# Paged grouped-query attention block with mixing, LoRA, rotary embedding and residual

A Trainium2 kernel in Tile, and a series of changes to it. Each change is traced through the code, then its result is given.

The kernel runs a slot plan: `at` files a call under a slot number and a list name, and `slot(i)` runs the lists of one slot, starting with "fetch" and "pool". `First` mixes and projects the 16 token tiles, `Turn` transposes cached pages into `kT_dram`, and `Block` and `Norm` project, normalise and rotate queries and keys into `qk_dram`. A step is one token tile in one of two head groups; its four `Unit`s take KG = 4 slots each and load pages, form scores, apply the softmax and multiply by the values. A last stage multiplies the results in `o_dram` by the output weights. Semaphores and slot releases are drawn from the accesses in the order in which the calls trace them, so a call must run after the calls that write what it reads.

## The inputs

The reference program's inputs, by name, type and shape:

~~~text
x: float32 [64, 32, 512]
itok_B_0_15: int32 [64]
itok_B_6_15: int32 [64]
itok_Bx16_0_63: int32 [64, 16]
itok_B_207_1644: int32 [64]
L0_cond_weights: float32 [16, 32, 32]
L1_cond_base_weight: float32 [512, 512]
L1_cond_base_bias: float32 [512]
L1_cond_lora_A_w: float32 [32, 16, 512]
L1_cond_lora_B_w: float32 [32, 512, 16]
L2_cond_Wq: float32 [4096, 512]
L2_cond_Wk: float32 [1024, 512]
L2_cond_Wv: float32 [1024, 512]
L2_cond_Wo: float32 [512, 4096]
L2_cond_q_norm_w: float32 [128]
L2_cond_k_norm_w: float32 [128]
L2_cond_k_cache: float32 [64, 32, 8, 128]
L2_cond_v_cache: float32 [64, 32, 8, 128]
L3_cond_weights: float32 [16, 32, 32]
~~~

## The kernel

This version passes the check below. Parts that the changes do not touch are left out, as marked.

~~~python
import math
from contextlib import ExitStack
import numpy as np
import concourse.bass as bass
import concourse.tile as tile
from concourse import mybir
from concourse._compat import with_exitstack
from concourse.masks import make_identity
F32 = mybir.dt.float32
I32 = mybir.dt.int32
AF = mybir.ActivationFunctionType
ALU = mybir.AluOpType
AX = mybir.AxisListType
PSUM = bass.MemoryType.PSUM
DRAM = bass.MemoryType.DRAM
SP = mybir.EngineType.SP
ENGINES = {
    mybir.EngineType.PE,
    mybir.EngineType.DVE,
    mybir.EngineType.Activation,
    mybir.EngineType.Pool,
    SP,
}
P = 128
B, S, HID = 64, 32, 512
NT = B * S // P
NB = P // S
NC = HID // P
D = 128
HK, REP = 8, 4
NPAIR = HK // 2
NG = 2
KG = HK // NG
L = 512
LA = L + S
PAGES, PSIZE = 64, 32
NPP = L // PSIZE
RANK = 16
THETA = 10000.0
EPS = 1e-6
SCALE = 1.0 / math.sqrt(D)
ROOT = math.sqrt(D)
BIG = 1e30
CUT = 9 * PSIZE
TWO_PI = 2.0 * math.pi
TWO_PI_HI = 6.28125
TWO_PI_LO = TWO_PI - TWO_PI_HI
PI_BELOW = 3.1415925
ROUND = 12582912.0
I_COND, I_ADAPT, I_POS, I_SEQ, I_TABLE = 0, NT, 2 * NT, 3 * NT, 3 * NT + B
N_INT = I_TABLE + B * NC
# ... lines 52 to 71 left out
):
    nc = tc.nc
    def across(ap, n):
        return bass.AP(tensor=ap.tensor, offset=ap.offset, ap=[[0, P], [1, n]])
    def gather(dst, table, index):
        nc.gpsimd.indirect_dma_start(
            out=dst,
            out_offset=None,
            in_=table,
            in_offset=bass.IndirectOffsetOnAxis(ap=index, axis=0),
        )
    const = ctx.enter_context(tc.tile_pool(name="const", bufs=1))
    dram = ctx.enter_context(tc.tile_pool(name="dram", bufs=1, space=DRAM))
    wpool = ctx.enter_context(tc.tile_pool(name="weights", bufs=1))
    small = ctx.enter_context(tc.tile_pool(name="small", bufs=4))
    ints_sb = wpool.tile([P, I_TABLE], I32, name="ints_sb", tag="w10")
    nc.sync.dma_start(out=ints_sb, in_=ints[:, :I_TABLE])
    table = const.tile([P, N_INT - I_TABLE], I32, name="table")
    ident = const.tile([P, P], F32, name="ident")
    make_identity(nc, ident)
    def same_batch(pool):
        same = pool.tile([P, P], F32, name="same")
        nc.gpsimd.memset(same, 0.0)
        for j in range(NB):
            nc.gpsimd.memset(same[j * S : (j + 1) * S, j * S : (j + 1) * S], 1.0)
        return same
    lane = const.tile([P, 1], I32, name="lane")
    nc.gpsimd.iota(lane, pattern=[[0, 1]], base=0, channel_multiplier=1)
    def lanes(name, n):
        i = const.tile([P, 1], I32, name=f"{name}_i")
        f = const.tile([P, 1], F32, name=f"{name}_f")
        nc.vector.tensor_scalar(i, lane, n - 1, None, ALU.bitwise_and)
        nc.vector.tensor_copy(f, i)
        return f
    lane32_f, lane16_f = lanes("lane32", S), lanes("lane16", RANK)
    def rows_of(pool, name, source, n, size, lanes, times=1.0, first=0.0, tag=None):
        i = pool.tile([P, n], I32, name=name, tag=tag or name)
        for c in range(0, n, 64):
            m = min(n - c, 64)
            f = small.tile([P, 64], F32, name=f"{name}_f", tag="rows_f", bufs=1)
# ... lines 112 to 119 left out
    minus_half = const.tile([P, 1], F32, name="minus_half")
    nc.gpsimd.memset(minus_half, -0.5)
    seq_f = const.tile([P, B], F32, name="seq_f")
    key_f = const.tile([P, LA], F32, name="key_f")
    def channel_diagonal(pool, same, table, t):
        rows = pool.tile([P, S], F32, name="mix_rows", bufs=2)
        gather(rows, table, cond_rows[:, t : t + 1])
        diag = pool.tile([P, NB, S], F32, name="mix_diag", bufs=4)
# ... lines 128 to 135 left out
    def load_kv_weights(g, kind, i, queue=nc.sync):
        if i == 0:
            w_sb[kind] = wpool.tile(
# ... lines 139 to 144 left out
    def load_q_weights(g, k, i, queue=nc.sync):
        if i == 0:
            w_sb["q", k] = wpool.tile([P, NC, REP * D], F32, name=f"wq{g}_{k}", tag=f"w{2 + k}")
        part = slice(i * NC // 2, (i + 1) * NC // 2)
        queue.dma_start(out=w_sb["q", k][:, part], in_=wq[KG * g + k][:, part])
    def load_o_weights(k, i, queue=nc.sync):
        if i == 0:
            tag = f"w{(1, 0, 2, 3, 4, 5, 6, 7)[k]}"
            w_sb["o", k] = wpool.tile([P, REP, HID], F32, name=f"wo{k}", tag=tag)
        part = slice(i * REP // 2, (i + 1) * REP // 2)
        queue.dma_start(out=w_sb["o", k][:, part], in_=wo[k][:, part])
    x_dram = [dram.tile([P, HID], F32, name=f"x_{t}") for t in range(NT)]
    xT_dram = [dram.tile([P, NC, P], F32, name=f"xT_{t}") for t in range(NT)]
    xS_dram = [dram.tile([P, 2, NC, P], F32, name=f"xS_{p}") for p in range(NT // 2)]
    rot_dram = [dram.tile([P, 2, 2, D], F32, name=f"rot_{t}") for t in range(NT)]
    kT_dram = [dram.tile([PAGES, D, KG * PSIZE], F32, name=f"kT_{g}") for g in range(NG)]
    v_dram = [dram.tile([PAGES * PSIZE, KG * D], F32, name=f"v_{g}") for g in range(NG)]
    vn_dram = [
        [dram.tile([P, KG * D], F32, name=f"vn_{g}_{t}") for t in range(NT)] for g in range(NG)
    ]
    qk_dram = [
        [dram.tile([NB, D, (1 + KG) * P], F32, name=f"qk_{g}_{t}") for t in range(NT)]
        for g in range(NG)
    ]
    o_dram = [
        [dram.tile([P, KG * REP, P], F32, name=f"o_{g}_{t}") for t in range(NT)] for g in range(NG)
    ]
    with ExitStack() as l2:
        proj = ExitStack()
        proj_pool = proj.enter_context(tc.tile_pool(name="proj", bufs=1, side="right"))
        first = ExitStack()
        first_pool = first.enter_context(tc.tile_pool(name="first", bufs=1, side="right"))
        start = ExitStack()
        start_pool = start.enter_context(tc.tile_pool(name="start", bufs=1, side="right"))
        ps_s = l2.enter_context(tc.tile_pool(name="ps_s", bufs=1, space=PSUM))
        ps_t = l2.enter_context(tc.tile_pool(name="ps_t", bufs=1, space=PSUM))
        ps_m = l2.enter_context(tc.tile_pool(name="ps_m", bufs=1, space=PSUM))
        ps_a = first.enter_context(tc.tile_pool(name="ps_a", bufs=1, space=PSUM))
        room = {}
        LAG = 2
        VLAG = LAG + 1
        SLOTS = NB * KG
# ... lines 187 to 189 left out
        class Turn:
            def __init__(self, g, c, pool, bufs):
                self.g, self.c, self.pool, self.bufs = g, c, pool, bufs
                self.first = 2 * g * PAGES * PSIZE + c * P
                self.rows = pool.tile([P, 2, 2 * D], F32, name="page_rows", bufs=bufs)
                nc.sync.dma_start(out=self.rows, in_=self.cached(0))
            def cached(self, what):
                return bass.AP(
                    tensor=kv_cache.tensor,
                    offset=kv_cache.offset + self.first * 4 * D + what * 2 * D,
                    ap=[[4 * D, P], [PAGES * PSIZE * 4 * D, 2], [1, 2 * D]],
                )
            def turn(self):
                if self.g:
                    self.ps = ps_t.tile([P, HID], F32, name="pageT_ps", tag="t")
                else:
                    self.ps = ps_s.tile([P, 2 * HID], F32, name="s_ps")
# ... lines 207 to 212 left out
            def keep(self):
                self.turned = self.rows.rearrange("d i f -> d (i f)").rearrange(
                    "d (p k s) -> d p k s", p=4, k=KG
                )
                nc.scalar.copy(
                    self.turned, self.ps[:, :HID].rearrange("d (k p s) -> d p k s", k=KG, p=4)
                )
            def store(self):
                c = self.c
                nc.sync.dma_start(
                    out=v_dram[self.g][c * P : (c + 1) * P, :].rearrange("k (i f) -> k i f", i=2),
                    in_=self.cached(1),
                )
                nc.sync.dma_start(
                    out=kT_dram[self.g][4 * c : 4 * c + 4].rearrange("p d f -> d p f"),
                    in_=self.turned.rearrange("d p k s -> d p (k s)"),
                )
        norm_w = {}
        def angles():
            raw_of = {}
            for name, src in (("q", q_norm), ("k", k_norm)):
                raw_of[name] = start_pool.tile([P, 2, D // 2], F32, name=f"{name}_raw")
# ... lines 235 to 237 left out
            freq = start_pool.tile([P, D // 2], F32, name="freq")
            nc.sync.dma_start(out=freq, in_=across(inv_freq, D // 2))
            yield
            pos = start_pool.tile([P, NT], F32, name="pos")
# ... lines 242 to 245 left out
            trig = w_sb["trig"] = wpool.tile([P, 2, NT, D // 2], F32, name="trig", tag="w8")
            first_two = wpool.tile([P, 2, NT, D // 2], F32, name="angles", tag="w6")
            last_two = wpool.tile([P, 2, n], F32, name="rests", tag="w7")
# ... lines 249 to 258 left out
            def wrap(bound, op, by):
                nc.vector.tensor_scalar(turns, rest, bound, by, op, ALU.mult)
                yield
                nc.vector.tensor_tensor(rest, rest, turns, ALU.add)
                yield
            def sine(i):
                nc.vector.tensor_scalar(clipped, rest, PI_BELOW, -PI_BELOW, ALU.min, ALU.max)
                nc.scalar.activation(trig[:, i].rearrange("p t f -> p (t f)"), clipped, AF.Sin)
# ... lines 267 to 284 left out
            for name, scale in (("q", -SCALE * ROOT), ("k", ROOT)):
                raw = raw_of[name]
                for what in ("cos", "sin"):
                    norm_w[name, what] = start_pool.tile(
# ... lines 289 to 294 left out
        def rotary(t):
# ... lines 296 to 298 left out
            else:
                rot = start_pool.tile([P, 2, 2, D], F32, name="rot", bufs=2)
# ... lines 301 to 311 left out
        def rotary_tile(pair, kind, i):
            if kind == "q":
                return proj_pool.tile([P, 2, D], F32, name=f"rot_q{i}")
            if i == 0:
                pair.rot_k = proj_pool.tile([P, 2, 2, D], F32, name="rot_k")
            return pair.rot_k[:, i]
        def store_rotary(t):
            rot = pair_of[0].steps[t].rot if t < 2 else rot_of.pop(t)
            for i, kind in enumerate("qk"):
                nc.sync.dma_start(out=rot_dram[t][:, i], in_=rot[kind])
        class First:
            def __init__(self, t):
                self.t = t
            def load(self):
                t = self.t
                self.x = first_pool.tile([P, HID], F32, name="x_sb", bufs=4)
                nc.sync.dma_start(out=self.x, in_=x[t * P : (t + 1) * P, :])
            def fetch(self):
                self.rows = first_pool.tile([P, S], F32, name="mix_rows", bufs=2)
                gather(self.rows, w0, cond_rows[:, self.t : self.t + 1])
                if self.t:
                    self.fetch_b()
            def fetch_b(self):
                if self.t % 2 == 0:
                    at = slice(self.t // 2, self.t // 2 + 1)
                    lora["b"] = first_pool.tile([P, HID], F32, name="b_rows", bufs=2)
                    gather(lora["b"], lora_b, lora["rows"][:, at])
                self.b_rows = lora["b"]
            def fetch_a(self):
                lora["a"] = first_pool.tile([P, HID], F32, name="a_rows")
                gather(lora["a"], lora_a, lora["rows"][:, self.t // 2 : self.t // 2 + 1])
            def diagonal(self):
                self.diag = first_pool.tile([P, NB, S], F32, name="mix_diag", tag="mix_diag", bufs=2)
# ... lines 345 to 350 left out
            def mix(self):
                self.ps = ps_a.tile([P, HID], F32, name="mix_ps", tag="mix")
# ... lines 353 to 359 left out
            def add(self):
                nc.vector.tensor_tensor(self.x, self.ps, self.x, ALU.add)
            def bias(self):
                nc.gpsimd.tensor_tensor(self.x, self.x, lora["bias"], ALU.add)
            def turn(self, src, name, tag):
                self.ps_of_turn = ps_a.tile([P, NC, P], F32, name=f"{name}_ps", tag=tag)
                for c in range(NC):
                    nc.tensor.transpose(
                        self.ps_of_turn[:, c, :], src[:, c * P : (c + 1) * P], ident
                    )
            def turn_a(self):
                self.turn(lora["a"], "aT", "to")
                self.ps_of_a = self.ps_of_turn
            def keep_a(self):
                lora["aT"] = first_pool.tile([P, NC, P], F32, name="aT")
                nc.scalar.copy(lora["aT"], self.ps_of_a)
            def turn_x(self):
                self.turn(self.x, "x1T", "tx")
                self.ps_of_x = self.ps_of_turn
            def keep_x(self):
                self.xT = first_pool.tile([P, NC, P], F32, name="x1T", bufs=2)
                nc.scalar.copy(self.xT, self.ps_of_x)
            def ranks(self):
                self.h = ps_a.tile([P, P], F32, name="h_ps", tag="tx")
# ... lines 384 to 391 left out
            def own_ranks(self):
                self.hT = first_pool.tile([P, P], F32, name="hT", bufs=2)
                nc.vector.tensor_tensor(self.hT, self.h, lora["mask"][self.t % 2], ALU.mult)
            def linear(self, chunks):
                if chunks[0] == 0:
                    self.ps = ps_a.tile([P, HID], F32, name="l1_ps", tag="l")
# ... lines 398 to 405 left out
            def turn_out(self):
                self.turn(self.x, "x2T", "to")
            def keep_out(self):
# ... lines 409 to 411 left out
                self.x2T = pool.tile([P, NC, P], F32, name=f"x_{name}")
# ... lines 413 to 415 left out
            def sums(self):
# ... lines 417 to 419 left out
                s = pool.tile([P, NC, P], F32, name="x_12")
                nc.vector.tensor_tensor(s[:, lo], b[:, lo], b[:, hi], ALU.add)
                nc.vector.tensor_tensor(s[:, hi], s[:, lo], a[:, lo], ALU.subtract)
                r = pool.tile([P, NC, P], F32, name="x_34")
# ... lines 424 to 426 left out
                if p == 0:
                    pair_of[0].x["12"], pair_of[0].x["34"] = s, r
            def queue(self):
                return nc.sync if self.t < NT - 3 else nc.gpsimd
            def store_x(self):
                self.queue().dma_start(out=x_dram[self.t], in_=self.x)
            def store(self):
                self.queue().dma_start(out=xT_dram[self.t], in_=self.x2T)
            def store_sums(self):
                for i in (0, 1):
                    self.queue().dma_start(out=xS_dram[self.t // 2][:, i], in_=self.s[i])
        lora = {}
        last_scores = []
        def own_ranks(i):
            mask_i = first_pool.tile([P, P], I32, name="mask_i")
# ... lines 442 to 444 left out
            low = first_pool.tile([P, P], F32, name="mask_low", tag="mix_diag", bufs=2)
            mask = first_pool.tile([P, P], F32, name=f"lora_mask{i}")
# ... lines 447 to 451 left out
            def __init__(self, s):
                self.g, self.t = steps[s]
                self.rot = {}
        class Pair:
# ... lines 456 to 465 left out
            def load(self, name):
# ... lines 467 to 473 left out
                self.x[name] = proj_pool.tile([P, n, P], F32, name=f"x_{name}2" if name == "b" else f"x_{name}")
                nc.sync.dma_start(out=self.x[name], in_=src)
            def load_rotary(self, kind):
                for i, step in enumerate(self.steps):
                    step.rot[kind] = rotary_tile(self, kind, i)
                    nc.sync.dma_start(
                        out=step.rot[kind], in_=rot_dram[step.t][:, "qk".index(kind)]
                    )
        KV = "kv"
        def block_sum(b, what):
# ... lines 484 to 487 left out
            if what != 3 and w_sb[key, what] is None:
                shape = [P, NC // 2, REP * D] if b == KV else [P, 2, NC // 2, REP * D]
                tag = {1: 9, 2: 10, 4: 11} if b == KV else {1: 6, 2: 7, 4: 8}
                w_sb[key, what] = wpool.tile(shape, F32, name=f"sum{what}", tag=f"w{tag[what]}")
# ... lines 492 to 499 left out
        def blocks(b):
            even, odd = (w_sb[1], w_sb[0]) if b == KV else (w_sb["q", 2 * b], w_sb["q", 2 * b + 1])
            found = {"11": even[:, lo], "21": even[:, hi], "3": odd[:, lo], "22": odd[:, hi]}
            for i in (1, 2, 4):
                tile_i = w_sb[KV if b == KV else 0, i]
                if tile_i is not None:
                    found[str(i)] = tile_i if b == KV else tile_i[:, b]
            return found
        class Block:
            ORDER = (
# ... lines 510 to 517 left out
            def __init__(self, pair, b, slots):
                self.pair, self.b, self.slots = pair_of[pair], b, slots
            def project(self, i, c):
                x, half, w = self.ORDER[i]
                if c == 0 and i % 2 and self.slots[2 * i] in range(front + 22, -2):
                    self.ps = ps_s.tile([P, 2 * HID], F32, name="s_ps")[:, :HID]
                elif c == 0:
                    self.ps = ps_m.tile([P, HID], F32, name="proj_ps", tag="m")
# ... lines 526 to 532 left out
            def new(self):
                return proj_pool.tile([P, 2, REP, D], F32, name="raw", bufs=4)
            def add(self, dst, src):
                nc.vector.tensor_tensor(
                    dst, self.ps.rearrange("p (h d) -> p h d", h=REP), src, ALU.add
                )
            def take(self, i):
                if i == 0:
                    self.late = self.new()
# ... lines 542 to 560 left out
            def store_values(self, i):
                step = self.pair.steps[i]
                nc.sync.dma_start(
                    out=vn_dram[step.g][step.t], in_=self.late[:, i].rearrange("p h d -> p (h d)")
                )
        class Norm:
            def __init__(self, block, i):
                self.block, self.i = block, i
                self.ss = small.tile([P, 2, REP], F32, name="ss")
            def squares(self, half):
                block = self.block
                self.raw = block.late if self.i == 1 else block.early
                sq = proj_pool.tile([P, D], F32, name="sq")
                for h in range(REP):
# ... lines 575 to 577 left out
            def power(self):
                nc.gpsimd.tensor_scalar(self.ss, self.ss, D * EPS, None, ALU.add)
                self.rstd = small.tile([P, 2 * REP], F32, name="rstd")
                nc.gpsimd.tensor_tensor(
                    self.rstd,
                    self.ss.rearrange("p i h -> p (i h)"),
# ... lines 584 to 586 left out
            def scale(self):
                raw = self.raw.rearrange("p i h d -> p (i h) d")
                nc.vector.tensor_tensor(
                    raw, raw, self.rstd.unsqueeze(2).to_broadcast([P, 2 * REP, D]), ALU.mult
                )
            def turns(self, what, d):
                if self.i == KV:
                    rot = self.block.pair.rot_k[:, :, what, d]
                    return rot.unsqueeze(2).to_broadcast([P, 2, REP, d.stop - d.start])
                rot = self.block.pair.steps[self.i].rot["q"][:, what, d]
                return rot.unsqueeze(1).to_broadcast([P, 2 * REP, d.stop - d.start])
            def heads(self, x):
                return x if self.i == KV else x.rearrange("p i h d -> p (i h) d")
            def straight(self):
                self.a = proj_pool.tile([P, 2, REP, D], F32, name="rot_a", bufs=2)
                nc.vector.tensor_tensor(
                    self.heads(self.a), self.heads(self.raw), self.turns(0, slice(0, D)), ALU.mult
                )
            def swapped(self):
                self.b = proj_pool.tile([P, 2, REP, D], F32, name="rot_b")
                half = D // 2
                for i in (0, 1):
                    dst, src = [slice(j * half, (j + 1) * half) for j in (i, 1 - i)]
                    nc.vector.tensor_tensor(
                        self.heads(self.b)[..., dst],
                        self.heads(self.raw)[..., src],
                        self.turns(1, dst),
                        ALU.mult,
                    )
            def sum(self):
                a, b = [x.rearrange("p i h d -> p (i h d)") for x in (self.a, self.b)]
                nc.gpsimd.tensor_tensor(a, a, b, ALU.add)
            def turn(self):
                self.turned = self.raw.rearrange("p i h d -> p (i h d)").rearrange(
                    "p (c m s) -> p c m s", c=NC, s=S
                )
                nc.vector.transpose(
                    self.turned, self.a.rearrange("p i h (c e) -> p c (i h) e", c=NC)
                )
            def store(self):
                pair = self.block.pair
                for i in (0, 1) if self.i == KV else (self.i,):
                    step = pair.steps[i]
                    if self.i == KV:
                        heads, first, n = slice(i * REP, (i + 1) * REP), 0, P
                    else:
                        heads, first, n = slice(0, 2 * REP), (1 + 2 * self.block.b) * P, 2 * P
                    for j in range(NB):
                        nc.sync.dma_start(
                            out=qk_dram[step.g][step.t][j][:, first : first + n].rearrange(
                                "(c e) f -> e c f", c=NC
                            ),
                            in_=self.turned[j * S : (j + 1) * S, :, heads, :].rearrange(
                                "e c m s -> e c (m s)"
                            ),
                        )
        class Unit:
            def __init__(self, u):
                self.u = u
                self.s, self.j = units[u]
                g, t = steps[self.s]
                self.g, self.t = g, t
                b = t * NB + self.j
                self.kT = room["kT"].tile([P, NPP + 1 + KG, KG, PSIZE], F32, name="kT")
                at = b * NC
                for i in range(NPP // NC):
                    _, page = nc.values_load_multi_w_load_instructions(
                        table[i * S : i * S + 1, at : at + NC],
# ... lines 655 to 659 left out
                    for c in range(NC):
                        nc.sync.dma_start(
                            out=self.kT[:, c * (NPP // NC) + i].rearrange("p k s -> p (k s)"),
                            in_=kT_dram[g][bass.ds(page[c], 1)].rearrange("a d f -> (a d) f"),
                        )
                self.b, self.v = b, []
            def fetch_values(self):
                at = slice(self.b * NC + len(self.v), self.b * NC + len(self.v) + 1)
                v = room["v"].tile([P, KG * D], F32, name="v_sb", bufs=8)
                gather(v, v_dram[self.g][:, :], v_rows[:, at])
                self.v.append(v)
            def mask(self):
                self.pen = room["attn"].tile([P, LA], F32, name="pen")
                nc.gpsimd.tensor_scalar(
                    self.pen, key_f, seq_f[:, self.b : self.b + 1], BIG, ALU.is_ge, ALU.mult
                )
            def fetch_new(self):
                self.v_new = room["v"].tile([P, D], F32, name="v_new", bufs=NB)
                nc.sync.dma_start(
                    out=self.v_new,
                    in_=vn_dram[self.g][self.t][self.j * S : (self.j + 1) * S, :].rearrange(
# ... lines 681 to 683 left out
            def fetch_heads(self):
                nc.sync.dma_start(
                    out=self.kT[:, NPP:].rearrange("p n k s -> p (n k s)"),
                    in_=qk_dram[self.g][self.t][self.j],
                )
            def begin(self):
                self.new = room["attn"].tile([P, KG, S], F32, name="p_new")
                self.sm, self.total, self.pT = {}, {}, {}
            def scores(self, k):
                q = self.kT[:, NPP + 1 + k].rearrange("p h s -> p (h s)")
                ps = ps_s.tile([P, 2 * HID], F32, name="s_ps")
                last_scores[:] = [ps]
                first, n1 = HID - CUT, CUT // PSIZE
                nc.tensor.matmul(
                    ps[:, first:HID], lhsT=q, rhs=self.kT[:, :n1, k, :], start=True, stop=True
                )
                nc.tensor.matmul(
                    ps[:, HID : first + LA], lhsT=q, rhs=self.kT[:, n1 : NPP + 1, k, :], start=True, stop=True
                )
                sm = self.sm[k] = room["attn"].tile([P, LA], F32, name="sm", bufs=3)
                top = small.tile([P, 1], F32, name="top")
                nc.vector.tensor_tensor_reduce(
                    out=sm,
                    in0=ps[:, first : first + LA],
                    in1=self.pen,
                    scale=1.0,
                    scalar=3e38,
                    op0=ALU.add,
                    op1=ALU.min,
                    accum_out=top,
                )
                total = self.total[k] = small.tile([P, 1], F32, name="total")
                nc.scalar.activation(sm, sm, AF.Exp, bias=top, scale=-1.0, accum_out=total)
            def divide(self, k):
                sm = self.sm[k]
                share = small.tile([P, 1], F32, name="share")
                nc.vector.reciprocal(share, self.total[k])
                nc.scalar.activation(sm[:, :L], sm[:, :L], AF.Copy, scale=share)
                nc.scalar.activation(self.new[:, k, :], sm[:, L:], AF.Copy, scale=share)
            def flip_new(self):
                if last_scores:
                    ps = last_scores.pop()[:, :P]
                else:
                    ps = ps_s.tile([P, 2 * HID], F32, name="s_ps")[:, :P]
                nc.tensor.transpose(ps, self.new.rearrange("p k s -> p (k s)"), ident)
                self.pT_new = room["attn"].tile([P, P], F32, name="pT_new", bufs=NB)
                nc.scalar.copy(self.pT_new, ps)
            def flip(self, k):
                ps = ps_t.tile([P, NC, P], F32, name="pT_ps", tag="t")
                for c in range(NC):
                    nc.tensor.transpose(ps[:, c, :], self.sm[k][:, c * P : (c + 1) * P], ident)
                pT = self.pT[k] = room["attn"].tile([P, NC, P], F32, name="pT")
                nc.vector.tensor_copy(pT, ps)
            def values(self, k, chunks):
                if self.j == 0 and chunks[0] == 0:
                    o_of[self.s, k] = room["o"].tile([P, NB, P], F32, name="o_ps", tag=f"o{k}")
                for c in chunks:
                    nc.tensor.matmul(
                        o_of[self.s, k][:, self.j, :],
                        lhsT=self.v[c][:, k * D : (k + 1) * D],
                        rhs=self.pT[k][:, c, :],
                        start=(self.j == 0 and c == 0),
                        stop=False,
                        skip_group_check=True,
                    )
            def values_new(self):
                for k in range(KG):
                    rows_k = slice(k * S, (k + 1) * S)
                    nc.tensor.matmul(
# ... lines 753 to 756 left out
                        stop=(self.j == NB - 1),
                        skip_group_check=True,
                    )
        def finish(s, k, copy):
            o_ps = o_of.pop((s, k))
            if s == len(steps) - 1 and k == KG - 1:
                oT = room["kT"].tile([P, NPP + 1 + KG, KG, PSIZE], F32, name="kT")[:, :REP]
                oT = oT.rearrange("p h k s -> p h (k s)")
            else:
                oT = room["attn"].tile([P, REP, P], F32, name="oT", bufs=3)
            oT_of[s, k] = oT
            copy(
                oT.rearrange("p h (j s) -> p h j s", j=NB),
                o_ps.rearrange("p j (h s) -> p h j s", h=REP),
            )
        def store(s, k):
            g, t = steps[s]
            queue = nc.sync if k < 2 and s < len(steps) - 3 else nc.gpsimd
            queue.dma_start(
                out=o_dram[g][t][:, k * REP : (k + 1) * REP], in_=oT_of.pop((s, k))
            )
        plan = {}
        def at(slot, where, do, *args):
            plan.setdefault((slot, where), []).append((do, args))
        def run(slot, where):
            for do, args in plan.pop((slot, where), ()):
                do(*args)
        step_of, pair_of, unit_of, turn_of, first_of = {}, {}, {}, {}, {}
        o_of, oT_of, rot_of = {}, {}, {}
        pieces = []
        busy = {}
        ROOM = 2.0
        COST = {"scale": 1.2, "straight": 1.2, "swapped": 1.3, "turn": 1.2}
        NEXT = {"scale": "straight", "straight": "swapped", "swapped": "turn"}
        def norm_piece(slot):
            for piece in pieces:
                ready, norm, name = piece
                if ready <= slot and busy.get(slot, 0) + COST[name] <= ROOM:
                    break
            else:
                return
            busy[slot] = busy.get(slot, 0) + COST[name]
            getattr(norm, name)()
            at_piece = pieces.index(piece)
            if name == "turn":
                pieces.pop(at_piece)
                at(slot, "store", norm.store)
                return
            later = name == "swapped"
            if later:
                at(slot + 1, "take", norm.sum)
            pieces[at_piece] = (slot + 2 * later, norm, NEXT[name])
        def begin_norm(slot, norm):
            at(slot + 1, "power", norm.power)
            pieces.append((slot + 2, norm, "scale"))
        def begin_block(pair, b, slots):
            block = Block(pair, b, slots)
            norms = [Norm(block, KV)] if b == KV else [Norm(block, 0), Norm(block, 1)]
            for i in range(7):
                for c in (0, 1):
                    at(slots[2 * i + c], "pe", block.project, i, c)
                last = slots[2 * i + 1]
                at(last, "act" if i == 0 else "take" if last < 0 else "dve", block.take, i)
                if b == KV:
                    squares = {4: (0, 0), 5: (0, 1)}.get(i)
                    if i in (1, 6):
                        at(last, "store", block.store_values, i // 5)
                else:
                    squares = {1: (0, 0), 4: (0, 1), 5: (1, 1), 6: (1, 0)}.get(i)
                if squares:
                    norm = norms[squares[0]]
                    at(last, "act", norm.squares, squares[1])
                    if i == (5 if b == KV else (4, 6)[squares[0]]):
                        at(last, "pe", begin_norm, last, norm)
                busy[last] = busy.get(last, 0) + 0.7 * (0, 1, 1, 1, 1, 2, 1)[i]
        def call(table, key, name, *args):
            getattr(table[key], name)(*args)
        def make(table, key, what, *args, **kw):
            table[key] = what(*args, **kw)
        WINDOW = 2 * SLOTS
        AHEAD = 6
        n_pairs = len(steps) // 2
        for i in range(n_pairs):
            home = WINDOW * (i - 1) - AHEAD
            g, p = divmod(i, NT // 2)
            if i == 0:
                at(home - 10, "fetch", make, pair_of, 0, Pair, 0)
            for w, name in ((23, "a"), (26, "12"), (29, "34"), (30, "b")):
                if i + 1 < n_pairs:
                    if name == "a":
                        at(home + w, "store", make, pair_of, i + 1, Pair, i + 1)
                    at(home + w, "store", call, pair_of, i + 1, "load", name)
            if i == 0:
                at(home + 4, "store", call, pair_of, 0, "load", "b")
            if i:
                at(home + 2, "fetch", call, pair_of, i, "load_rotary", "k")
                at(home + 9, "fetch", call, pair_of, i, "load_rotary", "q")
            for b, slots in (
                (KV, (0, 0, 1, 2, 3, 3, 4, 5, 6, 6, 7, 8, 9, 9)),
# ... lines 856 to 895 left out
        for t in range(NT):
# ... lines 897 to 921 left out
            at(home + 2, "power", call, *f, "add")
            at(home + 3, "store", call, *f, "store_x")
            at(home + 3, "turn", call, *f, "turn_out")
            at(home + 3, "keep", call, *f, "keep_out")
            at(home + 4, "store", call, *f, "store")
            if t % 2:
                at(home + 4, "dve", call, *f, "sums")
                at(home + 5, "store", call, *f, "store_sums")
            home = SLOTS * t + 9
            at(home - 6, "fetch", lambda t: make(turn_of, t, Turn, 1, t, room["pages"], 1), t)
            at(home, "turn", call, turn_of, t, "turn")
            at(home, "keep", call, turn_of, t, "keep")
            at(home + 1, "store", call, turn_of, t, "store")
        for c in range(NT):
            home = front + 6 + c if c > 3 else begin + 3 + c
            key = -1 - c
            at(home - 3 if c > 3 else begin, "fetch", make, turn_of, key, Turn, 0, c, start_pool, 5)
            where = "turn" if c > 3 else "pe" if c else "late"
            at(home, where, call, turn_of, key, "turn")
            if 0 < c < 4:
                plan[home, where].insert(0, plan[home, where].pop())
            at(home, "keep", call, turn_of, key, "keep")
            at(home + 1, "store", call, turn_of, key, "store")
            home = front + 6 + max(c - 1, 0) * 10 // NT
            at(home, "dve", rotary, c)
            at(home, "store", store_rotary, c)
        for u in range(len(units)):
            at(KG * (u - 1) if u > 1 else ready + 3 * u, "fetch", make, unit_of, u, Unit, u)
            at(KG * (u - 1) + 1 if u else -2, "pool", call, unit_of, u, "mask")
            for c in range(NC):
                at(KG * u - 2 + c, "pool", call, unit_of, u, "fetch_values")
            at(u // NB * SLOTS + 4 + 3 * (u % NB), "fetch", call, unit_of, u, "fetch_new")
            at(KG * u - 2, "fetch", call, unit_of, u, "fetch_heads")
            at(KG * u - 2, "act", call, unit_of, u, "begin")
        early = {}
        o_pools = []
        def early_tile(name):
            pool, tag = (wpool, "w8") if name == "a11" else (o_pools[0], "a11" if name == "s3" else name)
            early[name] = pool.tile([P, KG * REP, P], F32, name="o_in", tag=tag)
        def fetch_o(name, i):
            if i == 0:
                early_tile(name)
            part = slice(i * KG * REP // 2, (i + 1) * KG * REP // 2)
            g, t = int(name[2]) - 1, int(name[1]) - 1
            nc.gpsimd.dma_start(out=early[name][:, part], in_=o_dram[g][t][:, part])
        def early_sum(dst, a, b, op, i):
            if dst not in early:
                early_tile(dst)
            part = slice(i * KG * REP // 2, (i + 1) * KG * REP // 2)
            dst, a, b = [early[name][:, part] for name in (dst, a, b)]
            nc.vector.tensor_tensor(dst, a, b, op)
        def third_weights(k):
            dst = w_sb["o", k][:, :, HID // 2 :]
            nc.vector.tensor_tensor(dst, w_sb["o", KG + k][:, :, HID // 2 :], dst, ALU.subtract)
        def early_product(name, operand, group, half, i):
            if i == 0:
                early[name] = ps_m.tile([P, HID], F32, name="proj_ps", tag="m")
# ... lines 979 to 986 left out
        def early_keep(name):
            ps = early[name]
            tag = {"p1": "w9", "p2": "w10", "p7": "w11"}[name]
            early[name] = wpool.tile([P, HID // 2], F32, name=name, tag=tag)
            nc.scalar.copy(early[name], ps[:, : HID // 2])
# ... lines 992 to 1015 left out
        ):
            for i, w in enumerate(slots):
                at(home + w, "dve", early_sum, *what, i)
        def slot(i):
            run(i, "fetch")
            run(i, "pool")
# ... lines 1022 to 1062 left out
        with tc.manual_schedule(engines=ENGINES):
            adapt_sb = first_pool.tile([P, NT // 2], I32, name="adapt_sb")
# ... lines 1065 to 1075 left out
            lora["base"] = first_pool.tile([P, NC, HID], F32, name="base_sb")
            lora["bias"] = first_pool.tile([P, HID], F32, name="bias_sb")
# ... lines 1078 to 1082 left out
            for i in range(begin + 3, begin + 15):
                for _ in range(1 + (begin + 5 < i < begin + 11)):
                    at(i, "store", next, more, None)
            for j in (0, 1):
                at(begin + 5, "store", load_kv_weights, 0, 1, j)
                at(begin + 6, "store", load_kv_weights, 0, 0, j)
            for c in range(2 * KG):
                at(begin + 9 + c, "store", load_q_weights, 0, c // 2, c % 2)
            for i in range(begin + 1, begin + 11):
                slot(i)
                if i == begin + 2:
                    lora["mask"] = [own_ranks(0), own_ranks(1)]
                if i == begin + 9:
                    nc.vector.tensor_copy(seq_f, ints_sb[:, I_SEQ : I_SEQ + B])
                    key_i = wpool.tile([P, LA], I32, name="key_i", tag="w9")
                    nc.gpsimd.iota(key_i, pattern=[[1, LA]], base=0, channel_multiplier=0)
                    nc.vector.tensor_copy(key_f, key_i)
                    nc.vector.memset(key_f[:, L:], -BIG)
                    v_rows = rows_of(const, "v_rows", table, B * NC, PSIZE, lane32_f)
            for i in range(begin + 11, n + VLAG):
                if i == ready - 1:
                    start.close()
                    room["kT"] = l2.enter_context(tc.tile_pool(name="kT", bufs=2))
                if i == -2:
                    first.close()
                    pages = ExitStack()
                    room["pages"] = pages.enter_context(
                        tc.tile_pool(name="pages", bufs=1, side="right")
                    )
                    room["v"] = l2.enter_context(tc.tile_pool(name="v", bufs=2))
                    room["attn"] = l2.enter_context(tc.tile_pool(name="attn", bufs=2))
                    room["o"] = l2.enter_context(tc.tile_pool(name="ps_o", bufs=1, space=PSUM))
                if i == SLOTS * NT + 8:
                    pages.close()
                if i == n - 27:
                    assert not pieces
                    proj.close()
                    o_pools.append(
                        ctx.enter_context(tc.tile_pool(name="o_first", bufs=1, side="right"))
                    )
                slot(i)
            run(n + VLAG, "store")
        assert not plan and not pieces, plan
        assert next(more, "end") == "end"
    with ExitStack() as l3:
        sums = l3.enter_context(tc.tile_pool(name="sums", bufs=1))
        pool = l3.enter_context(tc.tile_pool(name="out", bufs=1))
        psum = l3.enter_context(tc.tile_pool(name="out_ps", bufs=2, space=PSUM))
        HALF = HID // 2
        def block(g, half):
            cols = slice(half * HALF, (half + 1) * HALF)
            return [w_sb["o", KG * g + k][:, :, cols] for k in range(KG)]
        def new_block(name):
            w = sums.tile([P, KG, REP, HALF], F32, name=name)
            return [w[:, k] for k in range(KG)]
        def combine(dst, a, b, op):
            for d, p, q in zip(dst, a, b):
                nc.vector.tensor_tensor(d, p, q, op)
        def product(o, w):
            ps = psum.tile([P, HID], F32, name="out_ps", tag="p", bufs=6)
# ... lines 1143 to 1151 left out
        def add(dst, a, b):
            nc.vector.tensor_tensor(dst, a, b, ALU.add)
        w11, w_3, w21, w22 = block(0, 0), block(0, 1), block(1, 0), block(1, 1)
        lo, hi = slice(0, HALF), slice(HALF, HID)
        def mixed(t, x3, diag):
            ps = psum.tile([P, HID], F32, name="mix_ps")
# ... lines 1158 to 1160 left out
            y = pool.tile([P, HID], F32, name="y", bufs=2)
# ... lines 1162 to 1164 left out
        with tc.manual_schedule(engines=ENGINES):
            waiting = []
            for pair in range(NT // 2):
                t = 2 * pair
                names = ("a11", "a12", "a21", "a22")
                if pair:
                    a11, a12, a21, a22 = [
                        (pool if pair % 2 and name < "a2" else o_pools[0]).tile(
# ... lines 1173 to 1180 left out
                x3 = [pool.tile([P, HID], F32, name="x3", bufs=4) for _ in (0, 1)]
                for i in (0, 1):
                    nc.sync.dma_start(out=x3[i], in_=x_dram[t + i])
                if pair:
                    p_1 = product(a11, w11)
                    p1 = pool.tile([P, HALF], F32, name="p1")
                    nc.scalar.copy(p1, p_1)
                    s3 = wpool.tile([P, KG * REP, P], F32, name="s3", tag="w8")
# ... lines 1189 to 1208 left out
                p17 = pool.tile([P, HALF], F32, name="p17")
# ... lines 1210 to 1246 left out
):
    import concourse.bacc as bacc
    from concourse.bass_utils import run_bass_kernel_spmd
    def lanes(v):
        return np.repeat(np.asarray(v).reshape(NT, NB).T, S, axis=0)
# ... lines 1252 to 1262 left out
    def contraction_first(w, n, width):
        return np.asarray(w).reshape(n, width, NC, P).transpose(0, 3, 2, 1)
    def by_pair(cache):
        return np.asarray(cache).reshape(PAGES * PSIZE, NPAIR, 2 * D).transpose(1, 0, 2)
# ... lines 1267 to 1290 left out
    args = [
        nc.dram_tensor(k, v.shape, mybir.dt.from_np(v.dtype), kind="ExternalInput").ap()
        for k, v in arrays.items()
    ]
    args.append(nc.dram_tensor("out", (B * S, HID), F32, kind="ExternalOutput").ap())
# ... lines 1296 to 1300 left out
~~~

## The check

Each version is built for the chip and then run in the instruction-level simulator with its race detector on. The run must end, and the outputs must be finite and agree with the reference within bounds. A version can fail by a data race (a PSUM bank conflict among them), a semaphore race, a deadlock, NaN or inf, wrong values, a read of memory that it has not written, or a refusal by the build. The simulator fills memory that was never written with NaN and refuses most reads of bytes that still belong to an earlier tile. Tile gives a tile its slot at its first write; tiles of one tag take their slots in the order in which the code first writes them, while other ready work may be reordered; a deadlock over slots is found when the kernel is built.

## Change 1, to the kernel above

This one passes the check and is taken as given; later changes start from it.

~~~diff
--- before.py
+++ after.py
@@ -560,7 +560,7 @@
                     self.add(self.u, self.u)
             def store_values(self, i):
                 step = self.pair.steps[i]
-                nc.sync.dma_start(
+                nc.scalar.dma_start(
                     out=vn_dram[step.g][step.t], in_=self.late[:, i].rearrange("p h d -> p (h d)")
                 )
         class Norm:
@@ -632,7 +632,7 @@
                     else:
                         heads, first, n = slice(0, 2 * REP), (1 + 2 * self.block.b) * P, 2 * P
                     for j in range(NB):
-                        nc.sync.dma_start(
+                        nc.scalar.dma_start(
                             out=qk_dram[step.g][step.t][j][:, first : first + n].rearrange(
                                 "(c e) f -> e c f", c=NC
                             ),
@@ -647,7 +647,7 @@
                 g, t = steps[self.s]
                 self.g, self.t = g, t
                 b = t * NB + self.j
-                self.kT = room["kT"].tile([P, NPP + 1 + KG, KG, PSIZE], F32, name="kT")
+                self.kT = room["kT"].tile([P, NPP + 1, KG, PSIZE], F32, name="kT", bufs=3)
                 at = b * NC
                 for i in range(NPP // NC):
                     _, page = nc.values_load_multi_w_load_instructions(
@@ -682,15 +682,17 @@
                     ),
                 )
             def fetch_heads(self):
+                heads = qk_dram[self.g][self.t][self.j]
                 nc.sync.dma_start(
-                    out=self.kT[:, NPP:].rearrange("p n k s -> p (n k s)"),
-                    in_=qk_dram[self.g][self.t][self.j],
-                )
+                    out=self.kT[:, NPP].rearrange("p k s -> p (k s)"), in_=heads[:, :P]
+                )
+                self.qT = room["kT"].tile([P, KG, REP * S], F32, name="qT", bufs=2)
+                nc.sync.dma_start(out=self.qT.rearrange("p k f -> p (k f)"), in_=heads[:, P:])
             def begin(self):
                 self.new = room["attn"].tile([P, KG, S], F32, name="p_new")
                 self.sm, self.total, self.pT = {}, {}, {}
             def scores(self, k):
-                q = self.kT[:, NPP + 1 + k].rearrange("p h s -> p (h s)")
+                q = self.qT[:, k]
                 ps = ps_s.tile([P, 2 * HID], F32, name="s_ps")
                 last_scores[:] = [ps]
                 first, n1 = HID - CUT, CUT // PSIZE
@@ -698,7 +700,7 @@
                     ps[:, first:HID], lhsT=q, rhs=self.kT[:, :n1, k, :], start=True, stop=True
                 )
                 nc.tensor.matmul(
-                    ps[:, HID : first + LA], lhsT=q, rhs=self.kT[:, n1 : NPP + 1, k, :], start=True, stop=True
+                    ps[:, HID : first + LA], lhsT=q, rhs=self.kT[:, n1:, k, :], start=True, stop=True
                 )
                 sm = self.sm[k] = room["attn"].tile([P, LA], F32, name="sm", bufs=3)
                 top = small.tile([P, 1], F32, name="top")
@@ -760,10 +762,10 @@
         def finish(s, k, copy):
             o_ps = o_of.pop((s, k))
             if s == len(steps) - 1 and k == KG - 1:
-                oT = room["kT"].tile([P, NPP + 1 + KG, KG, PSIZE], F32, name="kT")[:, :REP]
+                oT = room["kT"].tile([P, NPP + 1, KG, PSIZE], F32, name="kT", bufs=3)[:, :REP]
                 oT = oT.rearrange("p h k s -> p h (k s)")
             else:
-                oT = room["attn"].tile([P, REP, P], F32, name="oT", bufs=3)
+                oT = room["attn"].tile([P, REP, P], F32, name="oT", bufs=5)
             oT_of[s, k] = oT
             copy(
                 oT.rearrange("p h (j s) -> p h j s", j=NB),
@@ -771,7 +773,7 @@
             )
         def store(s, k):
             g, t = steps[s]
-            queue = nc.sync if k < 2 and s < len(steps) - 3 else nc.gpsimd
+            queue = nc.scalar if s < len(steps) - 1 else nc.gpsimd
             queue.dma_start(
                 out=o_dram[g][t][:, k * REP : (k + 1) * REP], in_=oT_of.pop((s, k))
             )
@@ -800,7 +802,7 @@
             at_piece = pieces.index(piece)
             if name == "turn":
                 pieces.pop(at_piece)
-                at(slot, "store", norm.store)
+                at(slot + 1, "take", norm.store)
                 return
             later = name == "swapped"
             if later:
@@ -820,7 +822,7 @@
                 if b == KV:
                     squares = {4: (0, 0), 5: (0, 1)}.get(i)
                     if i in (1, 6):
-                        at(last, "store", block.store_values, i // 5)
+                        at(last + 1, "take", block.store_values, i // 5)
                 else:
                     squares = {1: (0, 0), 4: (0, 1), 5: (1, 1), 6: (1, 0)}.get(i)
                 if squares:
@@ -834,7 +836,7 @@
         def make(table, key, what, *args, **kw):
             table[key] = what(*args, **kw)
         WINDOW = 2 * SLOTS
-        AHEAD = 6
+        AHEAD = 7
         n_pairs = len(steps) // 2
         for i in range(n_pairs):
             home = WINDOW * (i - 1) - AHEAD
@@ -927,7 +929,7 @@
             if t % 2:
                 at(home + 4, "dve", call, *f, "sums")
                 at(home + 5, "store", call, *f, "store_sums")
-            home = SLOTS * t + 9
+            home = SLOTS * t + 4
             at(home - 6, "fetch", lambda t: make(turn_of, t, Turn, 1, t, room["pages"], 1), t)
             at(home, "turn", call, turn_of, t, "turn")
             at(home, "keep", call, turn_of, t, "keep")
@@ -946,7 +948,7 @@
             at(home, "dve", rotary, c)
             at(home, "store", store_rotary, c)
         for u in range(len(units)):
-            at(KG * (u - 1) if u > 1 else ready + 3 * u, "fetch", make, unit_of, u, Unit, u)
+            at(KG * (u - 2) + 1 if u > 2 else ready + 3 * u, "fetch", make, unit_of, u, Unit, u)
             at(KG * (u - 1) + 1 if u else -2, "pool", call, unit_of, u, "mask")
             for c in range(NC):
                 at(KG * u - 2 + c, "pool", call, unit_of, u, "fetch_values")
@@ -1102,7 +1104,7 @@
             for i in range(begin + 11, n + VLAG):
                 if i == ready - 1:
                     start.close()
-                    room["kT"] = l2.enter_context(tc.tile_pool(name="kT", bufs=2))
+                    room["kT"] = l2.enter_context(tc.tile_pool(name="kT", bufs=1))
                 if i == -2:
                     first.close()
                     pages = ExitStack()
~~~

## Change 2, on top of change 1

~~~diff
--- before.py
+++ after.py
@@ -929,7 +929,7 @@
             if t % 2:
                 at(home + 4, "dve", call, *f, "sums")
                 at(home + 5, "store", call, *f, "store_sums")
-            home = SLOTS * t + 4
+            home = SLOTS * t + 9
             at(home - 6, "fetch", lambda t: make(turn_of, t, Turn, 1, t, room["pages"], 1), t)
             at(home, "turn", call, turn_of, t, "turn")
             at(home, "keep", call, turn_of, t, "keep")
~~~

The change moves the group-1 page turns, with their fetch, `keep` and `store`, five slots later, to `SLOTS * t + 9`, while units keep their fetch at `KG * (u - 2) + 1`. Two things are to be checked: whether the last `Turn.store` into `kT_dram[1]` precedes the first group-1 `Unit` that reads those pages, and whether every turn ends before `pages.close()`.

Turn 15 now has `home` = 16 * 15 + 9 = 249. Its `store` runs in slot 250 and writes `kT_dram[self.g][4 * c : 4 * c + 4]`, pages 60 to 63; turn 14 is stored in slot 234. The first group-1 unit is u = 64, and its fetch at `KG * (u - 2) + 1` is the "fetch" list of slot 249. There it copies sixteen pages, `kT_dram[g][bass.ds(page[c], 1)]`, chosen at run time out of all 64.

The reads of slot 249 are thus traced before the store of slot 250. The semaphores follow that order: the reads wait for turns 0 to 14 only, and the store of turn 15 waits for the reads. Pages 60 to 63 have never been written at that point, so each of them that the table of batch 0 names is NaN throughout.

The second place holds, since the last turn ends in slot 250 and `pages.close()` comes at `SLOTS * NT + 8` = 264. The values are safe as well: `fetch_values` starts in slot 254. The keys of unit 64 carry the NaN.

Verdict: it produces NaN or inf.

Result: the version produced NaN or inf.

~~~text
NonfiniteError: kT_1_149 has 16384 nan elements, 100%
~~~

## Change 3, on top of change 1

~~~diff
--- before.py
+++ after.py
@@ -773,7 +773,7 @@
             )
         def store(s, k):
             g, t = steps[s]
-            queue = nc.scalar if s < len(steps) - 1 else nc.gpsimd
+            queue = nc.sync if k < 2 and s < len(steps) - 3 else nc.gpsimd
             queue.dma_start(
                 out=o_dram[g][t][:, k * REP : (k + 1) * REP], in_=oT_of.pop((s, k))
             )
@@ -802,7 +802,7 @@
             at_piece = pieces.index(piece)
             if name == "turn":
                 pieces.pop(at_piece)
-                at(slot + 1, "take", norm.store)
+                at(slot, "store", norm.store)
                 return
             later = name == "swapped"
             if later:
~~~

The change returns `o_dram` stores to the split between `nc.sync` and `nc.gpsimd`, and puts `norm.store`, still on `nc.scalar`, back in the "store" list of the turn's own slot. Two things are to be checked: whether `self.turned` is written before that list issues its store, and whether each `oT` buffer is read out by its store before a later `finish` reuses it.

`norm_piece` first calls `getattr(norm, name)()`, which for "turn" traces `nc.vector.transpose` into `self.turned`. Only afterwards does `at(slot, "store", norm.store)` file the store. Had that list already run, the entry would stay behind and `assert not plan` would stop the build; the kernel above files it in the same list and builds. So the store is traced after the transpose, and its DMA on the Activation queue waits for VectorE. "store" of the slot also comes ahead of "take" of the next, so `fetch_heads` still follows.

`oT` has `bufs=5`, and a buffer is next written by the `copy` of a later `finish`. Its slot is released only after every accessor of the old tile, the store's DMA included. The kernel above builds with `bufs=3` and the same calls, and each store is traced before the next step's first copy. With five buffers the copy that reuses a slot waits for a DMA traced ahead of it, from `nc.sync` or `nc.gpsimd` alike. No buffer is overwritten early and no wait closes a circle.

Verdict: it passes the check.

Result: the version passed the check.

## Change 4, on top of change 1

~~~diff
--- before.py
+++ after.py
@@ -822,7 +822,7 @@
                 if b == KV:
                     squares = {4: (0, 0), 5: (0, 1)}.get(i)
                     if i in (1, 6):
-                        at(last + 1, "take", block.store_values, i // 5)
+                        at(last, "store", block.store_values, i // 5)
                 else:
                     squares = {1: (0, 0), 4: (0, 1), 5: (1, 1), 6: (1, 0)}.get(i)
                 if squares:
~~~

The change moves `store_values`, still on `nc.scalar`, from the "take" list of slot `last + 1` to the "store" list of slot `last`. Two things are to be checked: whether `block.take` has written `self.late[:, i]` in full before that list runs, and whether nothing that this write waits for stands behind the store on the Activation queue.

`block.take` of i = 1 and i = 6 is filed at `last` under "take" where `last < 0` and under "dve" otherwise, and the store now under "store" of the same slot. The kernel above has these same calls in these same lists, `at(last, "store", block.store_values, i // 5)`, and it passes. A "store" list that ran first would send a `late` half whose last sum was missing, so "store" follows both lists. The store is traced after `take`, and its DMA waits for the writes.

For its data, the store on the Activation queue waits only for instructions traced before it. `project` for the last chunk stands in "pe" of that slot, `add` is an `nc.vector.tensor_tensor`, and `take` of i = 0 stands in "act" of `slots[1]`, offset 0, while the stores have offsets 2 and 9. `late` already holds its `raw` slot from that first `take`, so these writes wait for no later release. Nothing needed stands behind the store, and `vn_dram` is written a slot sooner, still ahead of `fetch_new`.

Verdict: it passes the check.

Result: the version passed the check.
